# A change to a kernel

A Trainium2 kernel in raw Bass. Each change is traced through the code before it is run; then its result is given, and at the end why.

## The inputs

From the reference program:

~~~python
kernel_name = 'mk_sandwich_d2_jaxref_r4_3179f4'
~~~

The reference program's inputs, by name, type and shape:

~~~text
L0_attn_x: float32 [2, 1024, 1024]
L0_attn_Win: float32 [128, 1024]
L0_attn_bin: float32 [128]
L0_attn_ln1_w: float32 [4, 128]
L0_attn_ln1_b: float32 [4, 128]
L0_attn_phz_re: float32 [4, 128]
L0_attn_phz_im: float32 [4, 128]
L0_attn_lc_re: float32 [4, 128]
L0_attn_lc_im: float32 [4, 128]
L0_attn_sc_lin: float32 [4, 128]
L0_attn_ln2_w: float32 [4, 128]
L0_attn_ln2_b: float32 [4, 128]
L0_attn_W1: float32 [4, 512, 128]
L0_attn_b1: float32 [4, 512]
L0_attn_W2: float32 [4, 128, 512]
L0_attn_b2: float32 [4, 128]
L0_attn_lnl_w: float32 [128]
L0_attn_lnl_b: float32 [128]
L0_attn_Wout: float32 [1024, 128]
L0_attn_bout: float32 [1024]
L0_ffn_w1q: float32 [2752, 256]
L0_ffn_a1: float32 [2, 1024]
L0_ffn_b1: float32 [2752, 2]
L0_ffn_w3q: float32 [2752, 256]
L0_ffn_a3: float32 [2, 1024]
L0_ffn_b3: float32 [2752, 2]
L0_ffn_w2q: float32 [1024, 688]
L0_ffn_a2: float32 [2, 2752]
L0_ffn_b2: float32 [1024, 2]
L1_attn_Wq: float32 [1024, 1024]
L1_attn_Wkv: float32 [1024, 512]
L1_attn_Wo: float32 [1024, 1024]
L1_attn_bo: float32 [1024]
L1_ffn_W_org: float32 [1024, 1024]
L1_ffn_lora_down: float32 [8, 1024, 64]
L1_ffn_lora_up: float32 [8, 64, 1024]
L1_ffn_lora_keys: float32 [8, 128]
L1_ffn_Wq: float32 [128, 1024]
~~~

## The kernel

This version passes the check below. Parts that the changes do not touch are left out, as marked.

~~~python
from contextlib import ExitStack
import numpy as np
import concourse.bass as bass
from concourse import mybir
F32 = mybir.dt.float32
F32R = mybir.dt.float32r
ACT = mybir.ActivationFunctionType
ALU = mybir.AluOpType
AX = mybir.AxisListType.X
MUL, ADD, SUB = ALU.mult, ALU.add, ALU.subtract
NT = 16
D = 1024
# ... lines 13 to 21 left out
class Sig:
    def __init__(self, k, name, by=1, of=None, n=0):
        self.s = of.s if of else k.ctx.enter_context(k.nc.semaphore("s_" + name))
        self.by, self.n = by, n + (of.n if of else 0)
    def __call__(self, n):
        return self.s, (self.n + n) * self.by
# ... lines 28 to 37 left out
    def wait(self, n=None):
        self.e.wait_ge(self.s, self.n if n is None else n)
class K:
    def __init__(self, nc, ctx, io, out):
# ... lines 42 to 51 left out
        self.cst_in = Sig(self, "cst_in", 16)
        self.mh = Sig(self, "mh")
        self.mine = {e: Own(Sig(self, "own_" + e)) for e in ("act", "dve")}
        self.bar = Sig(self, "bar")
# ... lines 56 to 59 left out
        self.ldx = [Sig(self, f"ldx{i}", 16) for i in range(4)]
        self.stx = [Sig(self, f"stx{i}", 16) for i in range(4)]
        self.sty = [Sig(self, f"sty{i}", 16) for i in range(4)]
# ... lines 63 to 66 left out
    def sigs(self, pre, names):
        return [Sig(self, pre + n) for n in names.split()]
    def bank(self, b, n=1):
        return self.PS[:, 512 * b:512 * (b + n)]
# ... lines 71 to 166 left out
def load_bias(e, own, bias, ones, buf, loaded, sig):
# ... lines 168 to 174 left out
    e.tensor_tensor(bias[32:33, :], buf[32:33, :], bias[32:33, :].bitcast(F32), SUB).then_inc(sig.s, 1)
class StageA:
    def __init__(self, k, x_src, x_dst, xn_dst):
# ... lines 178 to 201 left out
        self.ldw = {n: Sig(k, "a_ld" + n, 16) for n in ("vec", "win", "rest", "bout")}
# ... lines 203 to 215 left out
    def plan(self):
# ... lines 217 to 220 left out
        for q in range(4):
            s = []
            for l in range(4):
# ... lines 224 to 229 left out
                for m in range(4):
                    s.append(("act", .65, "hid", 4 * l + m))
                    if m < 2:
                        s.append(("pe", .85, "up", 4 * l + m + 2))
                s += [("pe", 3.4, "down", l), ("dve", .6, "add", l)]
            steps.append(s + ln(8))
# ... lines 236 to 240 left out
        while any(at[q] < len(steps[q]) for q in range(4)):
# ... lines 242 to 254 left out
            self.order[e].append((name, q, i))
# ... lines 256 to 455 left out
    def dve(self, e):
# ... lines 457 to 463 left out
        e.tensor_tensor(self.win_l[:, :, :], self.xin[3][:, :].rearrange("p (c n) -> p c n", c=8),
                        self.win_h[:, :, :].bitcast(F32), SUB).then_inc(self.winl.s, 1)
        for i in range(NT + 2):
# ... lines 467 to 478 left out
            if i >= 2:
# ... lines 480 to 483 left out
                e.tensor_tensor(xl[:, :, cols], k.bank(2 * (t % 2), 2).rearrange("p (c n) -> p c n", c=8),
                                xh[:, :, cols].bitcast(F32), SUB).then_inc(self.xl.s, 1)
# ... lines 486 to 500 left out
    def phasors(self, e, own):
# ... lines 502 to 521 left out
        own(e.tensor_tensor(i1, t1, t2, SUB))
# ... lines 523 to 530 left out
    def dve_tab_all(self, e, own, level):
# ... lines 532 to 543 left out
        own(e.tensor_tensor(self.cosT[:, :, n:2 * n], T[2], T[0], SUB))
        own(e.tensor_tensor(self.sinT[:, :, n:2 * n], T[3], T[1], ADD))
        self.square(e, own, cn, sn)
    def square(self, e, own, cn, sn):
# ... lines 548 to 552 left out
        own(e.tensor_tensor(self.sm[:, 12, :], e2, e3, SUB))
# ... lines 554 to 558 left out
    def dve_tab(self, e, own, which):
# ... lines 560 to 564 left out
        for l in ls:
            own(e.scalar_tensor_tensor(out=self.cosT[:, l, n:2 * n], in0=self.cosT[:, l, 0:n], scalar=cn[:, l:l + 1],
                                       in1=self.tmp[:, l % 2, 0, 0:n], op0=MUL, op1=SUB))
# ... lines 568 to 639 left out
class StageB:
    def __init__(self, k, x_src, xn_src, x_dst, xn_dst):
# ... lines 642 to 666 left out
        self.ldn = [Sig(k, f"b_ldn{i}", 16) for i in range(2)]
        self.ldw = Sig(k, "b_ldw", 16)
        (self.zero_s, self.whi_s, self.wlo_s, self.tr_s, self.xt_s, self.fold_s, self.usb_s, self.xsum_s, self.xhi_s,
         self.xlo_s, self.low_s, self.lowc_s, self.lowd_s, self.up_s, self.silu_s, self.gate_s, self.g4_s, self.g1_s,
         self.ghi_s, self.glo_s, self.lora_s, self.u2c_s, self.sel2_s, self.s2hi_s, self.s2lo_s, self.down_s) = k.sigs(
            "b_", "zero whi wlo tr xt fold usb xsum xhi xlo low lowc lowd up silu gate g4 g1 ghi glo lora u2c sel2 "
# ... lines 673 to 959 left out
    def dve_piece(self, e, p):
# ... lines 961 to 964 left out
        e.tensor_tensor(lo, src, hi.bitcast(F32), SUB).then_inc(self.wlo_s.s, 1)
    def dve_prep(self, e, own, n, j):
        t, par = 2 * n + j // 3, n % 2
        if j == 6:
            o3 = self.k.bank(5).rearrange("p (v n) -> p v n", v=2)
            e.wait_ge(*self.lowc_s(n + 1))
            e.tensor_tensor(self.ux[64:96, par, :, :], o3[64:96], self.ur[64:96, :, :].bitcast(F32), SUB
                            ).then_inc(self.lowd_s.s, 1)
        elif j % 3 == 2:
# ... lines 974 to 986 left out
            e.tensor_tensor(self.xsl[:, par, :, cols], xs, self.xsh[:, par, :, cols].bitcast(F32), SUB
# ... lines 988 to 992 left out
    def dve_fold(self, e, n, r):
# ... lines 994 to 1005 left out
        e.tensor_tensor(self.gfl[0:rows, r, :], gf, self.gfh[0:rows, r, :].bitcast(F32), SUB).then_inc(self.glo_s.s, 1)
    def dve_s2(self, e, n):
        e.wait_ge(*self.s2hi_s(n + 1))
        e.tensor_tensor(self.gfl[64:96, 5, :], self.k.bank(5)[64:96, 0:256], self.gfh[64:96, 5, :].bitcast(F32), SUB
# ... lines 1010 to 1046 left out
                if s == 8 and n > 0:
                    T.dve_x_nm(e, 2 * n - 1)
                if 4 <= s <= 10 and n < 7:
                    self.dve_prep(e, own, n + 1, s - 4)
        self.dve_fold(e, 7, 5)
        self.dve_s2(e, 7)
        self.dve_down(e, own, 14, y)
        e.wait_ge(*self.down_s(16))
        T.dve_y(e, own, 15, y)
        T.dve_x(e, own, 14)
        T.dve_y_nm(e, 15)
        T.add(e, 15)
        T.dve_x_nm(e, 14)
        T.dve_x(e, own, 15)
        T.dve_x_nm(e, 15)
    def dve_down(self, e, own, t, y):
        T = self.tail
        e.wait_ge(*self.down_s(t + 1))
        T.dve_y(e, own, t, y)
        T.dve_y_nm(e, t)
        T.add(e, t)
    def pool(self, e):
        T = self.tail
        for t in range(NT):
            T.pool_y(e, t)
            if t < 14:
                T.pool_x(e, t)
        T.pool_x(e, 14)
        T.pool_x(e, 15)
ROUNDS = [(kt, max(128 * kt, 512 * half), 512 * half + 512) for half in range(2) for kt in range(4 * half + 4)]
MAXES = [(t, s, min(128 * t + 128, s + 512)) for t in range(8) for s in range(0, 128 * t + 128, 512)]
SCALE = float(1.0 / 32 ** 0.5)
SLOTS = [(r, g) for r in range(12) for g in range(4)]
HEADS = (0, 2, 4, 6, 1, 3, 5, 7)
LEAD = 12
def q_slots(first, step0, second, step1):
    return [first + step0 * n for n in range(8)] + [second + step1 * n for n in range(8)]
def q_job(o):
    return o, q_slots(48 * o - 112, 2, 48 * o - 94, 2), (48 * o - 95, 48 * o - 73)
JOBS = [("K0", None, None), ("K1", None, None), (0, None, None), (1, None, None), (2, None, None)]
JOBS += [q_job(3), q_job(4), q_job(5), (6, q_slots(172, 2, 188, 2), (194, 204)),
         ("K2", q_slots(208, 1, 217, 1), (217, 226)), (7, q_slots(230, 1, 239, 1), (241, 248)), q_job(8), q_job(9), q_job(10),
         ("K3", q_slots(405, 1, 414, 1), (414, 423)), (11, q_slots(427, 1, 436, 2), (436, 452)), q_job(12), q_job(13),
         q_job(14), q_job(15)]
JOB = {job[0]: n for n, job in enumerate(JOBS)}
RELOAD = [239 + 3 * n for n in range(8)] + [263 + 3 * n for n in range(8)]
class StageC:
    def __init__(self, k, xn_src):
        self.k, self.xn_src = k, xn_src
        nc = k.nc
        with ExitStack() as ctx:
            def sb(name, shape, dt=F32):
                return ctx.enter_context(nc.sbuf_tensor("c_" + name, shape, dt))
            self.xth, self.xtl = sb("xth", [128, 8, 1024], F32R), sb("xtl", [128, 8, 1024], F32R)
            self.K4, self.Q4 = sb("K4", [128, 8, 1024], F32R), sb("Q4", [128, 12, 1024], F32R)
            self.V = sb("V", [128, 8, 2, 8, 32])
            self.qh, self.ql = sb("qh", [128, 2, 512], F32R), sb("ql", [128, 512], F32R)
            self.wh, self.wl = sb("wh", [128, 8, 128], F32R), sb("wl", [128, 8, 128], F32R)
            self.mT = [sb(f"mT{i}", [32, 128], F32R) for i in range(2)]
            self.cH, self.cS = sb("cH", [128, 1024]), sb("cS", [128, 1024])
            self.raw = sb("raw", [128, 8, 128])
            with ExitStack() as early:
                self.x1l = early.enter_context(nc.sbuf_tensor("c_x1l", [128, 4, 1024], F32R))
                xin = [early.enter_context(nc.sbuf_tensor(f"c_xin{i}", [128, 1024], F32)) for i in range(2)]
                self.wh2, self.wl2 = (early.enter_context(nc.sbuf_tensor(f"c_w{i}2", [128, 8, 128], F32R)) for i in "hl")
            self.P, self.S = sb("P", [128, 3, 4, 512]), sb("S", [128, 4, 512])
        self.maskw = k.maskw
        self.mc = k.cmat[:, 0:64].rearrange("p (i g t) -> p i g t", i=2, g=4)
        self.rs = k.cmat[:, 64:80]
        self.xin = [xin[0][:, :], xin[1][:, :], self.cH[:, :], self.cS[:, :]]
        self.x1h, self.x1m = self.Q4[:, 0:8, :], self.Q4[:, 8:12, :]
        self.raws = {1: self.V[:, 6:8, :, :, :].rearrange("p a b g d -> p (a b g d)").rearrange("p (c n) -> p c n", c=8)}
        self.wvh = [self.K4[:, 4 * q, :].rearrange("p (c n) -> p c n", c=4) for q in range(2)]
        self.wvl = [self.K4[:, 4 * q + 2, :].rearrange("p (c n) -> p c n", c=4) for q in range(2)]
        self.x1_d = nc.dram_tensor("x1_d", (2, 128, 8, 1024), F32, kind="Internal").ap()
        (self.given_s, self.xtr_s, self.xhi_s, self.xlo_s, self.vmm_s, self.vcp_s, self.qmm_s, self.qhi_s, self.qlo_s,
         self.whi_s, self.wlo_s, self.amax_s, self.mx_s, self.mtr_s, self.mtc_s, self.score_s, self.exp_s, self.diag_s,
         self.psum_s, self.pv_s, self.sum_s, self.evv_s, self.evs_s, self.rec_s, self.mul_s) = k.sigs(
            "c_", "given xtr xhi xlo vmm vcp qmm qhi qlo whi wlo amax mx mtr mtc score exp diag psum pv sum evv evs rec mul")
        self.x0 = [k.used["x"][i] + k.extra[i] for i in range(4)]
        for i in range(4):
            k.extra[i] += 4
        self.wld = [Sig(k, f"c_wld{i}", 16) for i in range(2)]
        self.placed = [Sig(k, f"c_placed{g}", 16) for g in range(4)]
        self.k4 = Sig(k, "c_k4", 16)
        self.mrow = [Sig(k, f"c_mrow{i}", 16) for i in range(2)]
        self.den, self.ctx = [Sig(k, f"c_den{i}", 16) for i in range(2)], [Sig(k, f"c_ctx{i}", 16) for i in range(2)]
        self.x1st, self.x1ld = Sig(k, "c_x1st", 16), [Sig(k, f"c_x1ld{i}", 16) for i in range(2)]
        self.tables()
    def tables(self):
        self.step_at, self.evac_at, self.place_at, self.split_at = {}, {}, {}, {}
        for n, (what, slots, place) in enumerate(JOBS):
            if slots:
                for q, S in enumerate(slots):
                    self.step_at[S] = (n, q)
                self.evac_at[slots[7] + 1], self.evac_at[slots[15] + 1] = (n, 0), (n, 1)
                self.place_at[place[0]], self.place_at[place[1]] = (n, 0), (n, 1)
                self.split_at[slots[15] + 2] = n + 1
        turns = [(0, a) for a in range(48)] + [(0, 48)] + [(1, a) for a in range(LEAD)]
        for o in range(16):
            for s in range(48):
                A = 48 * o + s + 48 + LEAD
                if A < 768:
# ... lines 1150 to 1157 stand in the diff
    def turn_bank(self, o, a):
        return self.k.bank((3, 4, 6)[self.turn[o, a] % 3])
    def ldx(self, i, n):
        s = self.k.ldx[i]
        return s(self.x0[i] + n)
    def weight(self, n):
        io = self.k.io
        if n < 2:
            return io["wv"][:, 128 * n:128 * n + 128]
        what = JOBS[n - 1][0]
        if n == 2 or what in ("K2", "K3"):
            b = 0 if n == 2 else 1
            return io["wk"][:, 128 * b:128 * b + 128]
        j = HEADS[what % 8]
        return io["wq"][:, 128 * j:128 * j + 128]
    @staticmethod
    def piece_of(n):
        return 2 if n < 2 else n + 1
    @staticmethod
    def job_bank(n, part):
# ... lines 1178 to 1183 stand in the diff
            return [self.k4(24 * int(what[1]) + 12 * part + 12)]
        return [self.placed[g](6 * what + 3 * part + 3) for g in range(4)]
    @staticmethod
    def adds(o, r):
        return 10 * o + (max(r, 1) if r < 4 else max(r, 5) - 1)
    def sp_w(self, e, n):
        if n < len(JOBS) + 1:
            if n > 1:
                e.wait_ge(*self.wlo_s(1 if n == 2 else n))
            e.dma_start(self.raws.get(n, self.raw[:, :, :]), self.weight(n).rearrange("(c p) n -> p c n", p=128)).then_inc(self.wld[n % 2].s, 16)
    def sp_x(self, e, u):
        t = (u + 8) % 16
        if u >= 4:
            e.wait_ge(*self.xtr_s(u - 3))
        e.dma_start(self.xin[u % 4], self.xn_src[128 * t:128 * t + 128, :]).then_inc(self.k.ldx[u % 4].s, 16)
    def sp_place(self, e, n, part):
        what = JOBS[n][0]
        c = slice(512 * part, 512 * part + 512)
        e.wait_ge(*self.qlo_s(2 * n + part + 1))
        if what in ("K0", "K1", "K2", "K3"):
            first = (1, 0, 0, 1)[int(what[1])]
            if what == "K1":
                e.wait_ge(*self.given_s(3))
            elif what != "K0":
                e.wait_ge(*self.score_s(192 if what == "K2" else 384))
# ... lines 1209 to 1215 stand in the diff
        if o == 0:
            e.wait_ge(*self.x1st(16))
        if o >= 3:
            e.wait_ge(*self.score_s(48 * (o - 2)))
# ... lines 1220 to 1226 stand in the diff
        if o >= 3:
            e.wait_ge(*self.score_s(48 * (o - 2)))
        q = 4 * (o % 3)
        e.dma_start(self.Q4[96:97, q:q + 4, :].bitcast(F32).rearrange("a q (t n) -> a (q t) n", n=128),
                    self.mT[o % 2][:, :].bitcast(F32)).then_inc(self.mrow[o % 2].s, 16)
    def sp_finish(self, e, E, step):
        k, den, c = self.k, self.den[E % 2], slice(512 * (E % 2), 512 * (E % 2) + 512)
        sums, recs = k.sum_d[4 * E:4 * E + 4, :], k.rec_d[4 * E:4 * E + 4, :]
        n = 7 * (E // 2)
        if step == 0:
            e.wait_ge(*self.evs_s(E + 1))
            e.dma_start(sums, self.cS[0:128:32, c]).then_inc(den.s, 16)
        elif step == 1:
            e.wait_ge(*den(n + 1))
            if E > 0:
                e.wait_ge(*self.den[1 - E % 2](7 * ((E - 1) // 2) + 3))
            e.dma_start(self.rs[:, :], sums.rearrange("a (x y) -> (a x) y", y=16)).then_inc(den.s, 16)
        elif step == 2:
            e.wait_ge(*self.rec_s(E + 1))
            e.dma_start(recs.rearrange("a (x y) -> (a x) y", y=16), self.rs[:, :]).then_inc(den.s, 16)
        elif step == 3:
            e.wait_ge(*den(n + 3))
            for q in range(4):
                e.dma_start(self.cS[32 * q:32 * q + 32, c], recs[q, :].partition_broadcast(32)).then_inc(den.s, 16)
        else:
            b, j = E // 16, HEADS[E % 16 // 2]
# ... lines 1253 to 1259 stand in the diff
    def sp(self, e):
        self.sp_x(e, 0)
        self.sp_w(e, 0)
        self.sp_w(e, 1)
        for u in range(1, 4):
            self.sp_x(e, u)
        self.sp_w(e, 2)
        for u in range(4, 16):
            self.sp_x(e, u)
            if u == 11:
                self.sp_w(e, 3)
            if u >= 14:
                self.sp_place(e, 0, u - 14)
        self.sp_w(e, 4)
        for part in range(2):
            self.sp_place(e, 1, part)
        for n in (2, 3):
            for part in range(2):
                self.sp_place(e, n, part)
            self.sp_w(e, n + 3)
        self.sp_place(e, 4, 0)
        self.sp_mrow(e, 0)
        self.sp_place(e, 4, 1)
        self.sp_w(e, 7)
        for o in range(16):
            for s in range(48):
                S = 48 * o + s
                for step in range(5):
                    E = self.finish_at(S, step)
                    if E is not None:
                        self.sp_finish(e, E, step)
                if S in self.place_at:
                    self.sp_place(e, *self.place_at[S])
                if S in self.split_at:
                    self.sp_w(e, self.split_at[S] + 2)
                if s == 40 and o < 15:
                    self.sp_mrow(e, o + 1)
        self.sp_finish(e, 30, 4)
        for step in range(5):
            self.sp_finish(e, 31, step)
        for i in range(2):
            e.wait_ge(*self.ctx[i](16))
    def pe_x(self, e, u):
        k, bk = self.k, 2 * (u % 2)
        e.wait_ge(*self.ldx(u % 4, u // 4 + 1))
        if u >= 2:
            e.wait_ge(*self.xlo_s(u - 1))
        for c in range(8):
            m = e.transpose(k.PS[:, 512 * bk + 128 * c:512 * bk + 128 * c + 128], self.xin[u % 4][:, 128 * c:128 * c + 128],
                            k.ident)
        m.then_inc(self.xtr_s.s, 1)
    def x_of(self, early, c, cols):
        if early:
            return self.x1h[:, c, cols], (self.x1m if c < 4 else self.x1l)[:, c % 4, cols]
        return self.xth[:, c, cols], self.xtl[:, c, cols]
    def pe_v(self, e, u):
        o = self.k.bank(4 + u % 2)[:, 0:256]
        cols = slice(128 * (u % 8), 128 * (u % 8) + 128)
        e.wait_ge(*self.xlo_s(u + 1))
        if u == 0:
            e.wait_ge(*self.wlo_s(2))
        if u >= 2:
            e.wait_ge(*self.vcp_s(u - 1))
        for c in range(8):
            h, l = self.x_of(u < 8, c, cols)
            wh, wl = self.wvh[c // 4][:, c % 4, :], self.wvl[c // 4][:, c % 4, :]
            e.matmul(o, h, wh, start=c == 0, stop=False)
            e.matmul(o, h, wl, start=False, stop=False)
            m = e.matmul(o, l, wh, start=False, stop=c == 7)
        m.then_inc(self.vmm_s.s, 1)
    def pe_job(self, e, n, q):
        what, slots, _ = JOBS[n]
        part, c = q // 8, q % 8
        if c == 0:
            if part == 0:
                e.wait_ge(*self.wlo_s(self.piece_of(n) + 1))
            if what == 8:
                e.wait_ge(*self.x1ld[part](8))
            if slots:
                e.wait_ge(*self.qlo_s(2 * n + part))
            elif n > 0:
                e.wait_ge(*self.qlo_s(2 * n + part - 1))
            if n == 1 and part == 0:
                e.wait_ge(*self.vcp_s(16))
        cols = slice(512 * part, 512 * part + 512)
        o = self.k.bank(self.job_bank(n, part))
        h, l = self.x_of(what == "K0", c, cols)
        wh, wl = self.w(self.piece_of(n))
        e.matmul(o, wh[:, c, :], h, start=c == 0, stop=False)
        e.matmul(o, wh[:, c, :], l, start=False, stop=False)
        m = e.matmul(o, wl[:, c, :], h, start=False, stop=c == 7)
        if c == 7:
            m.then_inc(self.qmm_s.s, 1)
    def pe_turn(self, e, o, a):
        n = self.turn[o, a]
        if n >= 3:
            o2, a2 = self.turns[n - 3]
            if a2 >= 49:
                e.wait_ge(*self.evs_s(2 * o2 + (1 if a2 == 49 else 0)))
            else:
                e.wait_ge(*(self.mtc_s(o2 + 1) if a2 == 48 else self.mx_s(48 * o2 + a2 + 1)))
        return self.turn_bank(o, a)
    def pe_amax(self, e, o, a):
        g, (t, lo, hi) = a // 12, MAXES[a % 12]
        if a % 12 == 0:
            e.wait_ge(*self.placed[g](6 * (o + 1)))
        if a == 0 and o in (0, 8, 12):
            e.wait_ge(*self.k4({0: 48, 8: 72, 12: 96}[o]))
        bank = self.pe_turn(e, o, a)
        e.matmul(bank[:, 0:hi - lo], self.Q4[0:96, 4 * (o % 3) + g, 128 * t:128 * t + 128],
                 self.K4[0:96, HEADS[o % 8], lo:hi], start=True, stop=True).then_inc(self.amax_s.s, 1)
    def pe_mrow(self, e, o):
        e.wait_ge(*self.mx_s(48 * o + 48))
        bank = self.pe_turn(e, o, 48)
        e.transpose(bank[0:32, 0:128], self.mc[:, o % 2, :, :].rearrange("p g t -> p (g t)"), self.k.ident
                    ).then_inc(self.mtr_s.s, 1)
    def pe_score(self, e, o, r, g):
        kt, lo, hi = ROUNDS[r]
        i = 48 * o + 4 * r + g
        if r == 0 and g == 0:
            e.wait_ge(*self.mrow[o % 2](o // 2 + 1))
        if i >= 3:
            e.wait_ge(*self.exp_s(i - 2))
        e.matmul(self.k.bank(i % 3)[:, 0:hi - lo], self.K4[0:97, HEADS[o % 8], 128 * kt:128 * kt + 128],
                 self.Q4[0:97, 4 * (o % 3) + g, lo:hi], start=True, stop=True).then_inc(self.score_s.s, 1)
    def pe_pv(self, e, o, r):
        k, (kt, lo, hi) = self.k, ROUNDS[r]
        half = lo // 512
        E = 2 * o + half
        e.wait_ge(*self.exp_s(48 * o + 4 * r + 4))
        if lo == 128 * kt:
            e.wait_ge(*self.diag_s(8 * o + kt + 1))
        if kt == 0 and E > 0:
            e.wait_ge(*self.evv_s(E))
        P = self.P[:, (12 * o + r) % 3, :, :]
        for g in range(4):
            m = e.matmul(k.bank(5)[32 * g:32 * g + 32, lo - 512 * half:512], self.V[:, kt, o // 8, HEADS[o % 8], :],
                         P[:, g, 0:hi - lo], start=kt == 0, stop=kt == 4 * half + 3, skip_group_check=True)
        m.then_inc(self.pv_s.s, 1)
    @staticmethod
    def sum_turn(E):
        return (E // 2, 49) if E % 2 == 0 else (E // 2 + 1, 50)
    def pe_sum(self, e, E):
        k = self.k
        e.wait_ge(*self.psum_s(self.adds(E // 2, (3, 11)[E % 2])))
        bank = self.pe_turn(e, *self.sum_turn(E))
        for g in range(4):
            m = e.matmul(bank[32 * g:32 * g + 32, :], k.ones[:, 0:32], self.S[:, g, :], start=True, stop=True,
                         skip_group_check=True)
        m.then_inc(self.sum_s.s, 1)
    def pe(self, e):
        for u in range(18):
            if u < 16:
                self.pe_x(e, u)
            if u > 1:
                self.pe_v(e, u - 2)
            if u in (10, 11):
                for q in range(8):
                    self.pe_job(e, 0, 8 * (u - 10) + q)
        for n in (1, 2):
            for q in range(16):
                self.pe_job(e, n, q)
        ahead = [(0, a) for a in range(48)] + [(1, a) for a in range(LEAD)]
        for q in range(32):
            self.pe_job(e, 3 + q // 16, q % 16)
            for o, a in ahead[max(0, 5 * (q - 8) // 2):max(0, 5 * (q - 7) // 2)]:
                self.pe_amax(e, o, a)
                if a == 47:
                    self.pe_mrow(e, 0)
        for o in range(16):
            for s, (r, g) in enumerate(SLOTS):
                S = 48 * o + s
                self.pe_score(e, o, r, g)
                A = S + 48 + LEAD
                if A < 768:
                    self.pe_amax(e, A // 48, A % 48)
                if s == 38 and o < 15:
# ... lines 1437 to 1448 stand in the diff
        if n < len(JOBS) + 1:
            e.wait_ge(*self.wld[n % 2](n // 2 + 1))
            if n < 2:
                raw = self.raws.get(n, self.raw[:, :, :])
                for q in range(2):
                    m = e.copy(self.wvh[q][:, :, 128 * n:128 * n + 128], raw[:, 4 * q:4 * q + 4, :])
                m.then_inc(self.whi_s.s, 1)
                return
            if n >= 4:
                e.wait_ge(*self.qmm_s(2 * n - 4 if n < 7 else 2 * n - 2))
            e.copy(self.w(n)[0][:, :, :], self.raw[:, :, :]).then_inc(self.whi_s.s, 1)
    def act_x(self, e, u):
        cols = slice(128 * (u % 8), 128 * (u % 8) + 128)
        e.wait_ge(*self.xtr_s(u + 1))
        e.copy((self.x1h if u < 8 else self.xth)[:, :, cols], self.k.bank(2 * (u % 2), 2).rearrange("p (c n) -> p c n", c=8)
               ).then_inc(self.xhi_s.s, 1)
    def act_v(self, e, u):
        e.wait_ge(*self.vmm_s(u + 1))
        src = self.k.bank(4 + u % 2)[:, 0:256]
        e.copy(self.V[:, u % 8, :, (u // 8 + 1) % 2:8:2, :], src.rearrange("p (b g d) -> p b g d", b=2, g=4)
               ).then_inc(self.vcp_s.s, 1)
    def act_job(self, e, n, part):
        e.wait_ge(*self.qmm_s(2 * n + part + 1))
        if n > 0:
            for w in self.done(n - 1, part):
                e.wait_ge(*w)
        e.copy(self.qh[:, part, :], self.k.bank(self.job_bank(n, part))).then_inc(self.qhi_s.s, 1)
    def act_mrow(self, e, o):
        e.wait_ge(*self.mtr_s(o + 1))
        if o >= 2:
            e.wait_ge(*self.mrow[o % 2](o // 2))
        e.copy(self.mT[o % 2][:, :], self.turn_bank(o, 48)[0:32, 0:128]).then_inc(self.mtc_s.s, 1)
    def act_x1(self, e, n):
        part, q, low = n // 8, n // 2 % 4, n % 2
        c = slice(512 * part, 512 * part + 512)
        e.wait_ge(*self.xlo_s(4 * part + 4))
        x = (self.x1m if q < 2 else self.x1l)[:, 2 * q % 4:2 * q % 4 + 2, c] if low else self.x1h[:, 2 * q:2 * q + 2, c]
        e.dma_start(self.x1_d[low, :, 2 * q:2 * q + 2, c], x.bitcast(F32)).then_inc(self.x1st.s, 16)
    def act_reload(self, e, n):
        part, q, low = n // 8, n // 2 % 4, n % 2
        c = slice(512 * part, 512 * part + 512)
        e.wait_ge(*self.qmm_s(2 * JOB[7] + part + 1))
        e.dma_start((self.xtl if low else self.xth)[:, 2 * q:2 * q + 2, c].bitcast(F32), self.x1_d[low, :, 2 * q:2 * q + 2, c]
                    ).then_inc(self.x1ld[part].s, 16)
    def act_exp(self, e, o, r, g):
        kt, lo, hi = ROUNDS[r]
        i, R = 48 * o + 4 * r + g, 12 * o + r
        e.wait_ge(*self.score_s(i + 1))
        if g == 0 and R >= 3:
            e.wait_ge(*self.pv_s(R - 2))
            e.wait_ge(*self.psum_s(self.adds(*divmod(R - 3, 12))))
        e.activation(self.P[:, R % 3, g, 0:hi - lo], self.k.bank(i % 3)[:, 0:hi - lo], ACT.Exp, scale=SCALE).then_inc(self.exp_s.s, 1)
    def act_evac(self, e, E, sums):
        c = slice(512 * (E % 2), 512 * (E % 2) + 512)
        if sums:
            e.wait_ge(*self.sum_s(E + 1))
            if E >= 2:
                e.wait_ge(*self.mul_s(E - 1))
            e.copy(self.cS[:, c], self.turn_bank(*self.sum_turn(E))).then_inc(self.evs_s.s, 1)
            return
        e.wait_ge(*self.pv_s(12 * (E // 2) + (4, 12)[E % 2]))
        if E >= 2:
            e.wait_ge(*self.ctx[E % 2](E // 2))
        e.copy(self.cH[:, c], self.k.bank(5)).then_inc(self.evv_s.s, 1)
    def act(self, e):
        for u in range(19):
            if u < 16:
                self.act_x(e, u)
            if u == 0:
                self.act_w(e, 0)
                self.act_w(e, 1)
            if u in (6, 12):
                self.act_w(e, 2 if u == 6 else 3)
            if u >= 3:
                self.act_v(e, u - 3)
            if u in (12, 13):
                self.act_job(e, 0, u - 12)
            if 6 <= u < 14:
                self.act_x1(e, 2 * u - 12)
                self.act_x1(e, 2 * u - 11)
        for n in range(1, 5):
            for part in range(2):
                self.act_job(e, n, part)
                if n == 4 and part == 0:
                    self.act_mrow(e, 0)
            if n < 4:
                self.act_w(e, n + 3)
# ... lines 1536 to 1550 stand in the diff
                    self.act_w(e, self.split_at[S] + 1)
                if S in RELOAD:
                    self.act_reload(e, RELOAD.index(S))
                if s == 39 and o < 15:
                    self.act_mrow(e, o + 1)
        for sums in range(2):
            self.act_evac(e, 31, sums)
    def dve_w(self, e, n):
        if n < len(JOBS) + 1:
            e.wait_ge(*self.whi_s(n + 1))
            if n < 2:
                c = slice(128 * n, 128 * n + 128)
                raw = self.raws.get(n, self.raw[:, :, :])
                for q in range(2):
                    m = e.tensor_tensor(self.wvl[q][:, :, c], raw[:, 4 * q:4 * q + 4, :], self.wvh[q][:, :, c].bitcast(F32), SUB)
                m.then_inc(self.wlo_s.s, 1)
                return
            wh, wl = self.w(n)
            e.tensor_tensor(wl[:, :, :], self.raw[:, :, :], wh[:, :, :].bitcast(F32), SUB).then_inc(self.wlo_s.s, 1)
    def dve_x(self, e, u):
        cols = slice(128 * (u % 8), 128 * (u % 8) + 128)
        src = self.k.bank(2 * (u % 2), 2).rearrange("p (c n) -> p c n", c=8)
        e.wait_ge(*self.xhi_s(u + 1))
        if u < 8:
            e.tensor_tensor(self.x1m[:, :, cols], src[:, 0:4, :], self.x1h[:, 0:4, cols].bitcast(F32), SUB)
            e.tensor_tensor(self.x1l[:, :, cols], src[:, 4:8, :], self.x1h[:, 4:8, cols].bitcast(F32), SUB).then_inc(self.xlo_s.s, 1)
        else:
# ... lines 1578 to 1587 stand in the diff
        n = hi - lo
        m, r = self.mc[:, o % 2, g, t:t + 1], self.turn_bank(o, a)[:, 0:n]
        e.wait_ge(*self.amax_s(48 * o + a + 1))
        if a == 0 and o >= 2:
            e.wait_ge(*self.mtr_s(o - 1))
        if hi < 128 * t + 128:
            e.tensor_reduce(m, r, AX, ALU.max).then_inc(self.mx_s.s, 1)
            return
        if lo > 0:
            e.wait_ge(*self.mx_s(48 * o + a))
        e.tensor_tensor_reduce(out=r, in0=r, in1=self.maskw[:, 512 - n:512], scale=1.0, scalar=m if lo > 0 else -3.0e38,
                               op0=ADD, op1=ALU.max, accum_out=m).then_inc(self.mx_s.s, 1)
    def dve_rec(self, e, E):
        e.wait_ge(*self.den[E % 2](7 * (E // 2) + 2))
        e.reciprocal(self.rs[:, :], self.rs[:, :]).then_inc(self.rec_s.s, 1)
    def dve(self, e):
        k = self.k
        for u in range(16):
            self.dve_x(e, u)
            if u == 0:
                self.dve_w(e, 0)
                self.dve_w(e, 1)
                e.memset(self.maskw[:, 0:384], 0.0).then_inc(self.given_s.s, 1)
            if u in (6, 12):
                self.dve_w(e, 2 if u == 6 else 3)
            if u in (12, 13):
                self.dve_job(e, 0, u - 12)
        e.wait_ge(*self.vmm_s(16))
        e.memset(self.K4[96:97, 0:8:2, :].bitcast(F32), -1.0).then_inc(self.given_s.s, 1)
        e.memset(self.K4[96:97, 1:8:2, :].bitcast(F32), -1.0).then_inc(self.given_s.s, 1)
        e.wait_ge(*self.given_s(3))
        for n in (1, 2):
            for part in range(2):
                self.dve_job(e, n, part)
            self.dve_w(e, n + 3)
        ahead = [(0, a) for a in range(48)] + [(1, a) for a in range(LEAD)]
        for q in range(32):
            for o, a in ahead[max(0, 5 * (q - 8) // 2):max(0, 5 * (q - 7) // 2)]:
                self.dve_amax(e, o, a)
            if q % 8 == 7:
                self.dve_job(e, 3 + q // 16, q % 16 // 8)
            if q == 15:
                self.dve_w(e, 6)
        for o in range(16):
            for s in range(48):
                S = 48 * o + s
                A = S + 48 + LEAD
                if A < 768:
                    self.dve_amax(e, A // 48, A % 48)
                if S in self.evac_at:
                    self.dve_job(e, *self.evac_at[S])
                if S in self.split_at:
                    self.dve_w(e, self.split_at[S] + 1)
                E = self.finish_at(S, 2)
                if E is not None:
                    self.dve_rec(e, E)
        self.dve_rec(e, 31)
    def pool_mul(self, e, E):
        c = slice(512 * (E % 2), 512 * (E % 2) + 512)
        e.wait_ge(*self.den[E % 2](7 * (E // 2) + 7))
        e.tensor_tensor(self.cH[:, c], self.cH[:, c], self.cS[:, c], MUL).then_inc(self.mul_s.s, 1)
    def pool(self, e):
        S, adds = self.S, 0
        for o in range(16):
            for r, (kt, lo, hi) in enumerate(ROUNDS):
                P, E = self.P[:, (12 * o + r) % 3, :, :], 2 * o + r // 4 - r // 8
                n, at = hi - lo, lo - 512 * (lo // 512)
                e.wait_ge(*self.exp_s(48 * o + 4 * r + 4))
                if lo == 128 * kt:
                    e.affine_select(out=P[:, :, 0:128], in_=P[:, :, 0:128], compare_op=ALU.is_ge, fill=0.0, base=0,
                                    pattern=[[0, 4], [1, 128]], channel_multiplier=-1).then_inc(self.diag_s.s, 1)
                if kt == 0:
                    continue
                if r == 8 and o > 0:
                    self.pool_mul(e, 2 * o - 1)
                if r == 11:
                    self.pool_mul(e, 2 * o)
                before = S
                if kt == 1:
                    before = self.P[:, (12 * o + r - 1) % 3, :, :]
# ... lines 1668 to 1673 left out
                elif at > 0:
                    e.tensor_copy(S[:, :, 0:at], before[:, :, 0:at])
                e.tensor_tensor(S[:, :, at:512], before[:, :, at:512], P[:, :, 0:n], ADD).then_inc(self.psum_s.s, 1)
                adds += 1
        self.pool_mul(e, 31)
class StageO:
    def __init__(self, k, x_src, x_dst, xn_dst):
# ... lines 1681 to 1695 left out
        self.ldw = [Sig(k, f"o_ldw{i}", 16) for i in range(4)]
        self.ldi = [Sig(k, f"o_ldi{i}", 16) for i in range(3)]
        self.ldb, k.ldd = Sig(k, "o_ldb", 16), Sig(k, "o_ldd", 16)
# ... lines 1699 to 1781 left out
    def dve(self, e):
# ... lines 1783 to 1785 left out
        for c in range(8):
            e.wait_ge(*self.whi(c + 1))
            e.tensor_tensor(self.wl[:, c, :], self.stg[c][:, :], self.wh[:, c, :].bitcast(F32), SUB).then_inc(self.wlo.s, 1)
        for i in range(1, NT + 6):
# ... lines 1790 to 1799 left out
            if i - 1 < NT:
# ... lines 1801 to 1803 left out
                e.tensor_tensor(l[:, :, :], self.inr[t % 3][:, :].rearrange("p (c n) -> p c n", c=8), h[:, :, :].bitcast(F32), SUB
# ... lines 1805 to 1811 left out
class StageD:
    def __init__(self, k, old, x_src, xn_src, x_dst):
        self.k, self.xn_src = k, xn_src
        nc = k.nc
        with ExitStack() as ctx:
# ... lines 1817 to 1826 left out
            self.xT.append((sb("h1", [128, 8, 128], F32R), sb("l1", [128, 8, 128], F32R)))
        self.wos = [self.wo, self.yr[0], self.yr[1]]
        self.ldo = [Sig(k, "d_ldo", 16, old.ldw[i], 2) for i in range(3)]
        self.ldi = [Sig(k, "d_ldi", 16, old.ldi[i], (6, 5)[i]) for i in range(2)]
        (self.cd, self.cp, self.ca, self.ups, self.eff, self.sum, self.tr) = k.sigs(
            "d_", "cd cp ca ups eff sum tr")
        self.whi, self.wlo = Sig(k, "d_whi", 1, old.whi, 8), Sig(k, "d_wlo", 1, old.wlo, 8)
        self.xhi, self.xlo, self.out = (Sig(k, "d_out", 1, s, NT) for s in (old.xhi, old.xlo, old.out))
# ... lines 1835 to 1983 left out
    def dve_chunk(self, e, c):
# ... lines 1985 to 1991 left out
        e.tensor_tensor(l[:, c % 8, :], wo, h[:, c % 8, :].bitcast(F32), SUB).then_inc(self.wlo.s, 1)
    def dve(self, e):
# ... lines 1994 to 2005 left out
        for i in range(1, NT + 4):
# ... lines 2007 to 2014 left out
            if i - 1 < NT:
# ... lines 2016 to 2018 left out
                e.tensor_tensor(l[:, :, :], k.bank(0, 2).rearrange("p (c n) -> p c n", c=8), h[:, :, :].bitcast(F32), SUB
# ... lines 2020 to 2023 left out
def program(nc, io, out):
    with ExitStack() as ctx:
# ... lines 2026 to 2028 left out
        stages.append(StageD(k, stages[3], s[4], s[5], out))
# ... lines 2030 to 2124 left out
~~~

## The check

Each version is built for the chip and then run in the instruction-level simulator with its race detector on. The run must end, and the outputs must be finite and agree with the reference within bounds. A version can fail by a data race, a semaphore race, a deadlock, NaN or inf, wrong values, a read of memory that it has not written, or a refusal by the build. The simulator fills memory that was never written with NaN and refuses most reads of bytes that still belong to an earlier tile.

## Change 1, to the kernel above

~~~diff
--- before.py
+++ after.py
@@ -1150,8 +1150,8 @@
                     turns.append((A // 48, A % 48))
                 if s == 38 and o < 15:
                     turns.append((o + 1, 48))
-                if s == 7 and o > 0 or s == 23:
-                    turns.append((o, 49 if s == 23 else 50))
+                if s == 9 and o > 0 or s == 25:
+                    turns.append((o, 49 if s == 25 else 50))
         turns.append((16, 50))
         self.turn = {t: n for n, t in enumerate(turns)}
         self.turns = turns
@@ -1178,6 +1178,8 @@
         return 7 if JOBS[n][1] else 5 + 2 * part if n else 6 + part
     def w(self, n):
         return (self.wh2, self.wl2) if n in (3, 5) else (self.wh, self.wl)
+    def low(self, n, part):
+        return self.cH[:, 512:1024].bitcast(F32R) if n < 5 and part else self.ql[:, :]
     def done(self, n, part):
         what = JOBS[n][0]
         if what in ("K0", "K1", "K2", "K3"):
@@ -1209,7 +1211,7 @@
                 e.wait_ge(*self.amax_s(192 if what == "K2" else 384))
             for g in range(4):
                 j, s = 2 * g + first, slice(32 * g, 32 * g + 32)
-                for r, q in ((0, self.qh[s, part, :]), (32, self.qh[s, part, :]), (64, self.ql[s, :])):
+                for r, q in ((0, self.qh[s, part, :]), (32, self.qh[s, part, :]), (64, self.low(n, part)[s, :])):
                     e.dma_start(self.K4[r:r + 32, j, c].bitcast(F32), q.bitcast(F32)).then_inc(self.k4.s, 16)
             return
         o = what
@@ -1220,7 +1222,7 @@
             e.wait_ge(*self.amax_s(48 * (o - 2)))
         for g in range(4):
             q, s = 4 * (o % 3) + g, slice(32 * g, 32 * g + 32)
-            for r, x in ((0, self.qh[s, part, :]), (32, self.ql[s, :]), (64, self.qh[s, part, :])):
+            for r, x in ((0, self.qh[s, part, :]), (32, self.low(n, part)[s, :]), (64, self.qh[s, part, :])):
                 e.dma_start(self.Q4[r:r + 32, q, c].bitcast(F32), x.bitcast(F32)).then_inc(self.placed[g].s, 16)
     def sp_mrow(self, e, o):
         e.wait_ge(*self.mtc_s(o + 1))
@@ -1253,7 +1255,7 @@
             e.wait_ge(*self.mul_s(E + 1))
             e.dma_start(k.ctxT[128 * j:128 * j + 128, 1024 * b + c.start:1024 * b + c.stop], self.cH[:, c]
                         ).then_inc(self.ctx[E % 2].s, 16)
-    FINISH = (10, 13, 17, 20, 35)
+    FINISH = (11, 14, 18, 21, 37)
     def finish_at(self, S, step):
         o, s = divmod(S - self.FINISH[step], 48)
         return 2 * o - 1 if s == 0 and o > 0 else 2 * o if s == 16 and o >= 0 else None
@@ -1437,12 +1439,13 @@
                     self.pe_mrow(e, o + 1)
                 if S in self.step_at:
                     self.pe_job(e, *self.step_at[S])
-                if g == 3 and S > 3:
-                    self.pe_pv(e, *divmod(S // 4 - 1, 12))
-                if s == 7 and o > 0:
+                if g == 1 and S > 8:
+                    self.pe_pv(e, *divmod(S // 4 - 2, 12))
+                if s == 9 and o > 0:
                     self.pe_sum(e, 2 * o - 1)
-                if s == 23:
+                if s == 25:
                     self.pe_sum(e, 2 * o)
+        self.pe_pv(e, 15, 10)
         self.pe_pv(e, 15, 11)
         self.pe_sum(e, 31)
     def act_w(self, e, n):
@@ -1536,15 +1539,15 @@
         for o in range(16):
             for s, (r, g) in enumerate(SLOTS):
                 S = 48 * o + s
+                if s == 10 and o > 0:
+                    self.act_evac(e, 2 * o - 1, 1)
+                if s == 26:
+                    self.act_evac(e, 2 * o, 1)
                 self.act_exp(e, o, r, g)
-                if s == 4 and o > 0:
+                if s == 6 and o > 0:
                     self.act_evac(e, 2 * o - 1, 0)
-                if s == 9 and o > 0:
-                    self.act_evac(e, 2 * o - 1, 1)
-                if s == 20:
+                if s == 22:
                     self.act_evac(e, 2 * o, 0)
-                if s == 25:
-                    self.act_evac(e, 2 * o, 1)
                 if S in self.evac_at:
                     self.act_job(e, *self.evac_at[S])
                 if S in self.split_at:
@@ -1578,10 +1581,10 @@
             e.tensor_tensor(self.xtl[:, :, cols], src, self.xth[:, :, cols].bitcast(F32), SUB).then_inc(self.xlo_s.s, 1)
     def dve_job(self, e, n, part):
         e.wait_ge(*self.qhi_s(2 * n + part + 1))
-        if n + part > 0:
-            for w in self.done(n - 1 + part, 1 - part):
+        if n > 0:
+            for w in (self.done(n - 1, part) if n < 5 else self.done(n - 1 + part, 0 if n == 5 else 1 - part)):
                 e.wait_ge(*w)
-        e.tensor_tensor(self.ql[:, :], self.k.bank(self.job_bank(n, part)), self.qh[:, part, :].bitcast(F32), SUB
+        e.tensor_tensor(self.low(n, part), self.k.bank(self.job_bank(n, part)), self.qh[:, part, :].bitcast(F32), SUB
                         ).then_inc(self.qlo_s.s, 1)
     def dve_amax(self, e, o, a):
         g, (t, lo, hi) = a // 12, MAXES[a % 12]
~~~

### Trace

1. The diff, hunk by hunk.
 - `tables`: turns 49/50 move from s 23/7 to s 25/9 (banks 3, 4, 6).
 - New `low(n, part)`: `cH[:, 512:1024]` for n<5, part 1; otherwise `ql`.
 - `sp_place`: K4 and Q4 sources for the low part use `low`.
 - `FINISH`: (11, 14, 18, 21, 37).
 - `pe`: P·V is delayed one round, sums are at s 9 and 25, and a tail `pe_pv(15, 10)` is added.
 - `act`: sum evacuations go before exp at s 10/26; context evacuations move to s 6/22.
 - `dve_job`: waits change and the output becomes `low`.

2. Turn order. In `tables`, within one s, the order is amax, then 48, then 49/50. PE issues amax, then mrow at s 38, then job and pv, then the sum at s 9 or 25. For o=1, s=9, both lists hold the amax turn before (1,50); at s=25 the same holds for (o,49). Job bank 7 is outside the rotation. The final `turns.append((16, 50))` matches `sum_turn(31)` = (16,50). The two lists agree.

3. Does the delayed P·V cover every round once? `if g == 1 and S > 8`: the first is S=9, 9//4-2 = 0, so (0,0). A middle one is S=49: 12-2 = 10, so (0,10). The last is S=765: 191-2 = 189, so (15,9). The tail gives (15,10) and (15,11). All 192 are present and in order.

4. Can the delay deadlock ScalarE? `act_exp` for R>=3, g 0 waits `pv_s(R - 2)`, which is P·V of R-3. PE issues that at S = 4(R-1)+1, before score 4R. That P·V needs the exps of round R-3. P has 3 slots, and R-3, whose slot R takes, remains covered by this wait and by the `psum_s` wait. This closes.

5. Context evacuation. Round 11 of o-1 has index 12o-1, issued at S//4 = 12o+1, hence s=5 of o. `act_evac(2o-1, 0)` at s 6 waits `pv_s(12o)`. P·V (o,0) at s=9 waits `evv_s(2o)`. Score s=9 needs exps through s=6, which precede the evacuation, so nothing circles. For the even half, P·V (o,3) is at s=21, evacuation at s 22, and (o,4) at s=25. This is sound.

6. Sum evacuation. `pe_sum(2o-1)` is at s 9, and ACT waits for it before exp 10. PE reaches the sum after score 9, which needs exps only through 6, so it does not need exp 10. At 25/26 the pattern is the same. The turn that follows by three waits `evs_s`, which ACT supplies before exp 10. No cycle appears.

7. FINISH. Step 0 at s=11 waits `evs_s`, produced around s=10. For even E, step 4 falls at 48o+16+37 = 48o+53, in the next o. For E=30 this is 773 > 767, so the explicit `sp_finish(e, 30, 4)` still supplies it; E=29 ends at 757, inside the loop. `dve_rec` uses the same step 2. Pool's multiply of 2o at r=11 (s 44) is after step 3 at s 37. This closes.

8. `dve_job` waits. For n in 1..4, part p, `done(n-1, p)` frees that part's buffer. For n=5, part 0 writes `ql`, last used by (4,0), and `done(4, 0)` is awaited; part 1 awaits `done(5, 0)`. From n=6 the old rule holds. For n=0, nothing is awaited. `ql` has no earlier job. The question is whether `cH[:, 512:1024]` is free at (0,1).

9. Who else owns cH at that time? `self.xin = [xin[0][:, :], xin[1][:, :], self.cH[:, :], self.cS[:, :]]`. So cH is input slot 2, loaded by `sp_x` for u = 2, 6, 10, 14. For u=14, `e.wait_ge(*self.xtr_s(u - 3))` is `xtr_s(11)`: the load starts once block 10 is transposed. The DMA writes all 1024 columns, 512–1023 included. `pe_x(14)` then reads them after `ldx(2, 4)`.

10. When does job (0,1) write? In `dve`, `if u in (12, 13): self.dve_job(e, 0, u - 12)`, so part 1 follows `dve_x(13)`. Its waits are `xhi_s(14)` through `dve_x(13)`, which implies only `xtr_s(14)` (blocks 0 to 13), and `qhi_s(2)`. `act_job(0, 1)` runs at ACT u=13 after `act_v(10)`, needing `qmm_s(2)` from PE u=11 and `vmm_s(11)` from PE u=12.

11. Does any of these imply that block 14 was loaded and transposed? `pe_x(14)` raises xtr to 15, and the first DVE wait on its result is `dve_x(14)`, after the job write. PE reaches `pe_x(14)` after `pe_x(13)` and `pe_v(11)`, and neither requires or is required by the job write. SP's load of 14 comes before `sp_place(0, 0)` on SP and carries no wait on qlo. So no edge runs in either direction between DVE's write and the DMA's write of cH, nor between DVE's write and PE's transpose read.

12. Consequence on a likely schedule: the load may be in flight from xtr 11, while DVE writes after xtr 14. Either DVE overwrites the new x rows before `pe_x(14)` reads them, or the DMA overwrites the low half of K0. Then `sp_place(0, 1)`, waiting `qlo_s(2)`, would read cH too. Could the load finishing early rescue it? The Trainium skill's DMA page makes the completion semaphore the order an author has, and DVE waits on no `ldx` for block 14 here. The overlap stands.

13. Later jobs: (1,1) onward follow `given_s(3)` and `vmm_s(16)` on DVE, thus after all transposes. Job (4,1) leaves cH long before `act_evac(1, 0)`. The bitcast to F32R keeps the four-byte type, and VectorE may write SBUF. These raise nothing.

14. Weighing: the schedule shift traces clean. The borrowed half of cH at job (0,1) meets input block 14 with no ordering, a fault present in the printed lines on every schedule. Wrong values could follow, but the race detector should report the unordered accesses first. The forecast is a data race on cH.

Verdict before the run: it fails with a data race (chance of passing: 4 in 100).

### Result

The version failed with a data race.

~~~text
RaceCondition: Single-core race (core 0)
WRITE(c_cH) without proper synchronization with prior op READ(c_cH) which is PE instruction #5025, but this WRITE is only synchronized with PE instructions through #4996.
Prior Instruction I-7542 :  PE Matmult out=[dt.float32@PS_set+512:[[4096, 128], [1, 128]]] in=[dt.float32@cst_set:[[392, 128], [1, 128]], dt.float32@c_cH_set+512:[[1024, 128], [1, 128]]] start_tensor_calc=True stop_tensor_calc=True is_transpose=True tile_size=(128, 128) tile_position=(0, 0) 
Current Instruction I-21781 : DVE TensorTensor wait:S[s_c_qhi]>=2 out=[dt.float32r@c_cH_set+512:[[1024, 128], [1, 512]]] in=[dt.float32@PS_set+3584:[[4096, 128], [1, 512]], dt.float32@c_qh_set+512:[[1024, 128], [1, 512]]] op=AluOpType.subtract  update:S[s_c_qlo]++1
~~~

## Trying a fix

Steps 9 to 11: DVE I-21781 is job (0,1), synchronized through PE #4996; PE #5025 transposes block 14 from c_cH. A repair supplies `xtr_s(15)`. Step 8 also lost two orders: between placement batches, and of (4,1)'s cH reads before `act_evac(1, 0)`. SP and ACT waits restore them.

~~~diff
--- before.py
+++ after.py
@@ -1203,4 +1203,7 @@
         c = slice(512 * part, 512 * part + 512)
         e.wait_ge(*self.qlo_s(2 * n + part + 1))
+        if 0 < 2 * n + part < 11:
+            for w in self.done(n - 1 + part, 1 - part):
+                e.wait_ge(*w)
         if what in ("K0", "K1", "K2", "K3"):
             first = (1, 0, 0, 1)[int(what[1])]
@@ -1511,4 +1514,7 @@
             return
         e.wait_ge(*self.pv_s(12 * (E // 2) + (4, 12)[E % 2]))
+        if E == 1:
+            for w in self.done(4, 1):
+                e.wait_ge(*w)
         if E >= 2:
             e.wait_ge(*self.ctx[E % 2](E // 2))
@@ -1582,4 +1588,6 @@
     def dve_job(self, e, n, part):
         e.wait_ge(*self.qhi_s(2 * n + part + 1))
+        if n == 0 and part == 1:
+            e.wait_ge(*self.xtr_s(15))
         if n > 0:
             for w in (self.done(n - 1, part) if n < 5 else self.done(n - 1 + part, 0 if n == 5 else 1 - part)):
~~~

PE raises xtr to 15 after waiting for block 14's load, so load and transpose precede the write; PE needs only `xlo_s(13)` there, already given. SP's waits keep a later batch from filling `k4(12)` or `placed` counts early. ACT's wait comes before the evacuation at S 54, where PE has met only two of four `placed` groups. The waits rest on DMAs already issued, so no cycle appears. A left-out line or a further hazard of the delayed schedule remains the risk. Chance of passing: 83 in 100.

The patched version passed the check.

The run confirms the three waits together; none was run alone, nor was the patched version on a chip. They cure the fault and keep both low buffers. SP's waits give up overlap between placement batches of jobs 0 to 5; a count per part would keep it. "PE needs only `xlo_s(13)`" is false: `pe_x(14)` also waits for `ldx(2, 4)`. The `cH` reads are new, not an order that step 8 "lost". "The waits rest on DMAs already issued" holds for the waits of SP and ACT alone. DVE's `xtr_s(15)` rests on PE's transpose of block 14, whose load may not be issued yet; SP issues it after `xtr_s(11)`, without needing the job write, so no cycle arises.

## Why change 1 failed

The deciding rule, from the code and the message: a write must be ordered after every earlier access to the same bytes, and between engines that order takes a wait, directly or through a chain of waits. In the passing kernel every job wrote `ql`, so input slot 2 was never shared with a job; later borrowing jobs follow `vmm_s(16)`, hence every transpose.

The second rule: an increment that a wait does not count must be ordered after that wait or after the increments that it counts. The old chain in `dve_job` held each batch of placements until the previous one had landed. The change let a batch start while the one before was in flight on the same count.

A chip could be harmed too: the Trainium skill's overview says engines run independently unless a semaphore orders them, so block 14's input or K0's low part could be overwritten (not run).

The trace in hindsight. The forecast was right. Steps 9 to 11 decided it, but for one clause of step 11: "neither requires or is required by the job write" is false of `pe_x(13)`, which the job write requires through `dve_x(13)` and `xhi_s(14)`. That orders nothing for `pe_x(14)`, so the conclusion stands. The message settles the transpose half; the DMA half was not reported.

Step 8 is false in "`done(n-1, p)` frees that part's buffer". Both parts raise one count, and part 1 no longer waits for part 0's DMAs, so for job 1 `k4(24 * 1 + 12)` = 36 can be reached with part 1's increments among them. The Trainium skill's DMA page says two DMAs in flight on one semaphore can fill each other's count. That second hazard was not run alone; in the patched version SP waits for each batch before it issues the next, up to job (5, 0).

Step 13 names no wait behind "Job (4,1) leaves cH long before `act_evac(1, 0)`". That evacuation is at S = 54, while PE waits for `placed[2](18)` and `placed[3](18)` only at S = 60 and 72, and `act_job(5, 1)` waits for them only at S = 65. So in the failing version no wait for `placed[2](18)` or `placed[3](18)` stands before ScalarE overwrites `cH`. The patched version waits for `done(4, 1)` there.

To carry over. When a job's output moves into a borrowed buffer, list every read and write through that buffer's aliases, before and after the loan, and find the wait at each end. When a wait between two parts is dropped, check whether they share a completion count.
